# A change to a kernel

A Trainium2 kernel in raw Bass. Each change is traced through the code before it is run; then its result is given, and at the end why.

## The inputs

From the reference program:

~~~python
kernel_name = 'mk_seq_postln_d1_jaxref_r8_4600a5'
~~~

The reference program's inputs, by name, type and shape:

~~~text
L0_attn_x: float32 [4, 1024, 256]
L0_attn_wq: float32 [256, 2048]
L0_attn_wk: float32 [256, 512]
L0_attn_wv: float32 [256, 64]
L0_attn_wo: float32 [256, 256]
L0_ffn_in_gamma: float32 [256]
L0_ffn_in_beta: float32 [256]
L0_ffn_agg_w: float32 [256, 256]
L0_ffn_agg_b: float32 [256]
L0_ffn_pn_gamma: float32 [256]
L0_ffn_pn_beta: float32 [256]
L0_ffn_d1_w: float32 [256, 1024]
L0_ffn_d1_b: float32 [1024]
L0_ffn_d2_w: float32 [1024, 256]
L0_ffn_d2_b: float32 [256]
L0_ffn_bc_w: float32 [256, 256]
L0_ffn_bc_b: float32 [256]
L0_ffn_gate_w: float32 [256, 256]
L0_ffn_gate_b: float32 [256]
L0_ffn_out_gamma: float32 [256]
L0_ffn_out_beta: float32 [256]
~~~

## The kernel

This version passes the check below.

~~~python
from contextlib import ExitStack
import concourse.bass as bass
from concourse import mybir
from concourse.alu_op_type import AluOpType as ALU
P = 128
D = 256
KT = D // P
SEQ, BATCH = 1024, 4
CHUNK = 512
NCH = SEQ * BATCH // CHUNK
NSTORE = BATCH
TILES = CHUNK // P
HEADS, GROUPS, REP = 16, 4, 4
DV = D // HEADS
VW = DV + 1
BLK, FRONT = 64, 32
NBLK = CHUNK // BLK
EXT = BLK + FRONT
KSPLIT = EXT + 3 * BLK
XW = EXT + CHUNK
KEYS = FRONT + 2 * BLK
H = 1024
HT = H // P
STEPS = 4
WQ0, WK0, WV0 = 0, HEADS * P, (HEADS + GROUPS) * P
WALL = WV0 + GROUPS * DV
EPS1, EPS2 = 1e-5, 1e-6
EPILOGUE = {(2, "A"): ["OT0"], (2, "B"): ["OT1"], (3, "A"): ["OP0"], (3, "B"): ["OP1"], (3, "C"): ["BN"],
            (4, "B"): ["NM"], (5, "A"): ["X1T0"], (5, "B"): ["X1T1"], (6, "A"): ["G0"], (6, "B"): ["G1"]}
PREPARE = {(12, "A"): ["XT0"], (12, "B"): ["XT1"], (12, "C"): ["XTE"]}
THOUGHT = ["TN", "TA"] + ["TT", "TH", "TD"] * STEPS + ["TU", "TB", "TC0", "TC1"]
FINAL = ["FA", "FB", "FC", "FD", "FE"]
MISC_JOBS = {"V", "OT0", "OT1", "OP0", "OP1", "X1T0", "X1T1", "G0", "G1", "XT0", "XT1", "XTE"} | set(THOUGHT)
N_EPI, N_PREP, N_THOUGHT = 8, 3, len(THOUGHT)
PROJECT = {(0, "A"): "K", (0, "B"): "E", (1, "A"): 0, (1, "B"): 1, (2, "A"): 2, (3, "A"): 3}
PROJECT_LAST = {(1, "A"): "K", (1, "B"): "E", (2, "A"): 0, (2, "B"): 1, (3, "A"): 2, (3, "B"): 3}
PJOBS = ["K", "E", 0, 1, 2, 3]
THOUGHT_AT = [(6, "A"), (6, "B")] + [(7 + 2 * n + m // 2, "AB"[m % 2]) for n in range(STEPS) for m in range(3)]
THOUGHT_AT += [(14, "C"), (15, "A"), (15, "B"), (15, "C")]
FINAL_AFTER = [0, 1, 2, 4, 5]
def plan(it, kind):
    steps = {(1, "A"): [("V", it)]}
    def add(at, names, arg):
        steps.setdefault(at, []).extend((n, arg) for n in names)
    if kind != "first":
        for at, names in EPILOGUE.items():
            add(at, names, it - 1)
    if kind == "thought":
        for n, name in enumerate(THOUGHT):
            add(THOUGHT_AT[n], [name], n)
    if kind in ("final", "last"):
        for n, name in enumerate(FINAL):
            add((FINAL_AFTER[n], "C"), [name], ("S", it - 5, (it - 5) * 2))
            add((6 + FINAL_AFTER[n], "C"), [name], ("E", it - 1, (it - 5) * 2 + 1))
    if kind == "last":
        for n, name in enumerate(FINAL[:3]):
            add((12 + n, "C"), [name], ("S", 3, 6))
    if kind != "last":
        for at, names in PREPARE.items():
            add(at, names, it + 1)
    return steps
def misc_base(it):
    if isinstance(it, int) and it == 0:
        return N_PREP
    return it * (1 + N_EPI + N_PREP) - N_EPI + N_PREP
def build(nc, x_steps, w_all, wo_t, gate_t, agg_t, bc_t, d1_t, d2_t, d1b_t, vec128, vec4, rope, mask_std,
          mask_edge, ident_bf, ident_f, select, out):
    f32, f32r, bf16 = mybir.dt.float32, mybir.dt.float32r, mybir.dt.bfloat16
    ACT = mybir.ActivationFunctionType
    AX = mybir.AxisListType
    ctx = ExitStack()
    with ctx:
        sb = lambda n, s, d=f32: ctx.enter_context(nc.sbuf_tensor(n, s, d))
        ps = lambda n, s: ctx.enter_context(nc.psum_tensor(n, s, f32))
        sem = lambda n: ctx.enter_context(nc.semaphore(n))
        w_hi, w_lo = sb("w_hi", [P, KT, WALL], f32r), sb("w_lo", [P, KT, WALL], f32r)
        wo_sb, gate_w = sb("wo_sb", [P, KT, D]), sb("gate_w", [P, KT, D])
        agg_w, bc_w = sb("agg_w", [P, KT, D]), sb("bc_w", [P, KT, D])
        d1_w, d2_w, d1_b = sb("d1_w", [P, KT, H]), sb("d2_w", [P, HT, D]), sb("d1_b", [P, HT])
        v128, v4 = sb("v128", [P, 3, D]), sb("v4", [BATCH, 7, D])
        gate_b, out_gamma, out_beta = (v128[:, n, :] for n in range(3))
        in_gamma, in_beta, agg_b, pn_gamma, pn_beta, d2_b, bc_b = (v4[:, n, :] for n in range(7))
        rope_sb = sb("rope_sb", [P, 2, XW])
        std_sb, edge_sb = sb("std_sb", [P, 2 * BLK], bf16), sb("edge_sb", [P, 2, KEYS], bf16)
        id_bf, id_f, sel = sb("id_bf", [P, P], bf16), sb("id_f", [P, P]), sb("sel", [BATCH, BATCH, P])
        x_in = sb("x_in", [P, 1 + TILES, D])
        x_hi, x_lo = sb("x_hi", [P, KT, XW], f32r), sb("x_lo", [P, KT, XW], f32r)
        rope_c, rope_s = sb("rope_c", [P, 2, CHUNK]), sb("rope_s", [P, 2, CHUNK])
        q_sb = sb("q_sb", [P, 2, 2, NBLK, P])
        k_ext, k_sb = sb("k_ext", [P, EXT]), sb("k_sb", [P, 2, NBLK, KEYS])
        v_sb, vf_sb = sb("v_sb", [P, NBLK, GROUPS, VW]), sb("vf_sb", [P, GROUPS, 4 * VW])
        neg_max = sb("neg_max", [P, 4, 2])
        prob = sb("prob", [P, 2, 4, KEYS])
        prob_f = sb("prob_f", [P, 2, 4, FRONT])
        prob_t = sb("prob_t", [P, 2, 5 * P])
        rcp, o_sb = sb("rcp", [P, 2, 4]), sb("o_sb", [P, NBLK, P])
        e_t = sb("e_t", [P, KT, CHUNK])
        y, x1, z = sb("y", [P, TILES, D]), sb("x1", [P, TILES, D]), sb("z", [P, TILES, D])
        store = sb("store", [P, 2, NSTORE, TILES * D])
        stats, mv = sb("stats", [P, TILES, 6]), sb("mv", [P, TILES, 2])
        rstd, half_pow = sb("rstd", [P, 2, TILES]), sb("half_pow", [P, TILES])
        eps1, eps2 = sb("eps1", [P, TILES]), sb("eps2", [P, TILES])
        carry = sb("carry", [1, 1])
        f1 = d1_w[:, 0, :].rearrange("p (t d) -> p t d", t=TILES)
        f2 = d1_w[:, 1, :].rearrange("p (t d) -> p t d", t=TILES)
        fstats, fmv, frstd = sb("fstats", [P, TILES, 6]), sb("fmv", [P, TILES, 2]), sb("frstd", [P, 2, TILES])
        bc_sb = sb("bc_sb", [P, BATCH, D])
        last_x, th = sb("last_x", [BATCH, D]), sb("th", [BATCH, D])
        tn, tst, tmv, trs = sb("tn", [BATCH, D]), sb("tst", [BATCH, 6]), sb("tmv", [BATCH, 2]), sb("trs", [BATCH, 2])
        t_t, hid, hid_g = sb("t_t", [P, KT, BATCH]), sb("hid", [P, HT, BATCH]), sb("hid_g", [P, HT, BATCH])
        stage_w = store[:, :, :, :].rearrange("p a n d -> p (a n d)")[:, 0:KT * WALL].rearrange("p (k n) -> p k n", k=KT)
        pj = [ps(f"pj{n}", [P, 512]) for n in range(2)]
        s_ps = [ps(f"s_ps{n}", [P, 512]) for n in range(2)]
        pt_ps, pf_ps = ps("pt_ps", [P, 512]), ps("pf_ps", [P, 512])
        pv_ps, misc = ps("pv_ps", [P, 512]), ps("misc", [P, 512])
        v_ps = [misc[:, t * GROUPS * DV:(t + 1) * GROUPS * DV] for t in range(TILES + 1)]
        w_loaded, c_loaded, ffn_loaded = [sem(f"w_loaded{k}") for k in range(KT)], sem("c_loaded"), sem("ffn_loaded")
        x_loaded, rope_loaded, edge_loaded, res_loaded = sem("x_loaded"), sem("rope_loaded"), sem("edge_loaded"), sem("res_loaded")
        const_step, const_set, hi_split, w_split = sem("const_step"), sem("const_set"), sem("hi_split"), sem("w_split")
        proj_done, rope_mul, rope_add, k_ready = sem("proj_done"), sem("rope_mul"), sem("rope_add"), sem("k_ready")
        s_done, max_done, exp_done = sem("s_done"), sem("max_done"), sem("exp_done")
        t_done, pt_ready, pv_done, rcp_done, o_ready, front_ready = sem("t_done"), sem("pt_ready"), sem("pv_done"), sem("rcp_done"), sem("o_ready"), sem("front_ready")
        misc_done, misc_read, xhi_ready = sem("misc_done"), sem("misc_read"), sem("xhi_ready")
        bn_done, mv_ready, ve_ready, rstd_ready, x1_ready = sem("bn_done"), sem("mv_ready"), sem("ve_ready"), sem("rstd_ready"), sem("x1_ready")
        tanh_ready, x1_stored, tail_x = sem("tanh_ready"), sem("x1_stored"), sem("tail_x")
        f_gated, f_sum, f_bn, f_mv, f_ve, f_rstd = sem("f_gated"), sem("f_sum"), sem("f_bn"), sem("f_mv"), sem("f_ve"), sem("f_rstd")
        f_norm, f_scaled, f_added, stored = sem("f_norm"), sem("f_scaled"), sem("f_added"), sem("stored")
        th_rows, th_mv, th_ve, th_rstd = sem("th_rows"), sem("th_mv"), sem("th_ve"), sem("th_rstd")
        th_link, gelu_ready = sem("th_link"), sem("gelu_ready")
        S_N, Q_N, P_N = 32, 16, 24
        P_FIRST = len(PJOBS)
        def thought_jobs(kind):
            return N_THOUGHT if kind in ("final", "last", "tail") else 0
        def walk(kind, it, place, state):
            for name, arg in state["steps"].get(place, []):
                idx = state["base"] + state["n"]
                if name in MISC_JOBS:
                    state["n"] += 1
                yield name, arg, idx
        def state_of(it, kind):
            return {"steps": plan(it, kind), "base": misc_base(it) + thought_jobs(kind), "n": 0}
        def columns(what):
            return {"K": (0, KSPLIT), "E": (KSPLIT, XW)}.get(what, (EXT, XW))
        def proj_at(g, j, place):
            table = PROJECT_LAST if g == 3 else PROJECT
            what = table.get((j, place))
            return None if what is None else (6 * g + PJOBS.index(what), what)
        def chunks(eng, body):
            body(0, "first")
            with eng.Fori(1, 4) as it:
                body(it, "store")
            body(4, "thought")
            with eng.Fori(5, 7) as it:
                body(it, "final")
            body(7, "last")
        tail_plan = [(n, ("S", 3, 6)) for n in FINAL[3:]] + [(n, 7) for n in ("OT0", "OT1", "OP0", "OP1", "BN", "NM", "X1T0", "X1T1", "G0", "G1")]
        tail_plan += [(n, ("E", 7, 7)) for n in FINAL]
        def tail_steps():
            idx = misc_base(7) + N_THOUGHT + 1 + N_EPI
            for name, arg in tail_plan:
                yield name, arg, idx
                if name in MISC_JOBS:
                    idx += 1
        thought_over = misc_base(5) + N_THOUGHT
        def sources(src, n):
            if src == "S":
                at = bass.ds(n, 1)
                xs, ts = (store[:, k, at, :].rearrange("p a (t d) -> p (a t) d", t=TILES) for k in range(2))
                return xs, ts, bc_sb[:, at, :]
            return x1[:, :, :], z[:, :, :], bc_sb[:, bass.ds(n - NSTORE, 1), :]
        block = ctx.enter_context(nc.Block())
        @block.sync
        def _(sp):
            def load_x(n):
                sp.dma_start(x_in[0:EXT, 0, :], x_steps[bass.ds(n, 1), 0:EXT, :].rearrange("a p d -> (a p) d")).then_inc(x_loaded, 16)
                sp.dma_start(x_in[:, 1:, :], x_steps[bass.ds(n, 1), EXT:XW, :].rearrange("a (t p) d -> (a p) t d", p=P)).then_inc(x_loaded, 16)
            def load_rope(n, half):
                sp.dma_start(rope_sb[:], rope[bass.ds(half, 1)].rearrange("a p c n -> (a p) c n")).then_inc(rope_loaded, 16)
            def load_edge(half):
                sp.dma_start(edge_sb[:], mask_edge[bass.ds(half, 1)].rearrange("a p u n -> (a p) u n")).then_inc(edge_loaded, 16)
            sp.dma_start(id_f[:], ident_f).then_inc(c_loaded, 16)
            load_x(0)
            sp.dma_start(stage_w[:, 0, :], w_all[:, 0, :]).then_inc(w_loaded[0], 16)
            sp.dma_start(stage_w[:, 1, :], w_all[:, 1, :]).then_inc(w_loaded[1], 16)
            load_rope(0, 0)
            sp.dma_start(id_bf[:], ident_bf).then_inc(c_loaded, 16)
            sp.dma_start(std_sb[:], mask_std).then_inc(c_loaded, 16)
            load_edge(0)
            for dst, src in ((wo_sb, wo_t), (gate_w, gate_t), (agg_w, agg_t), (bc_w, bc_t), (d1_w, d1_t),
                             (d2_w, d2_t), (d1_b, d1b_t), (v128, vec128), (v4, vec4), (sel, select)):
                sp.dma_start(dst[:], src).then_inc(ffn_loaded, 16)
            def body(it, kind):
                base = misc_base(it) + thought_jobs(kind)
                if kind != "last":
                    sp.wait_ge(misc_done, base)
                    load_x(it + 1)
                    sp.wait_ge(rope_mul, it * P_N + P_N)
                    half = {"first": 0, "thought": 1, "final": 1}.get(kind)
                    nxt = half if half is not None else (it + 1) // NSTORE
                    load_rope(it + 1, nxt)
                if kind != "first":
                    sp.wait_ge(x1_ready, it)
                sp.dma_start(y[:], x_steps[bass.ds(it, 1), EXT:XW, :].rearrange("a (t p) d -> (a p) t d", p=P)).then_inc(res_loaded, 16)
                if kind != "last":
                    sp.wait_ge(s_done, it * S_N + 3 * 8 + 2)
                    load_edge(nxt)
            chunks(sp, body)
        @block.tensor
        def _(pe):
            mm = nc.tensor.matmul
            def split_mm(o, w, x):
                for k in range(KT):
                    for n, (a, b) in enumerate(((w_hi, x_hi), (w_hi, x_lo), (w_lo, x_hi))):
                        last = mm(o, w(a, k), x(b, k), start=(k == 0 and n == 0), stop=(k == KT - 1 and n == 2))
                return last
            def project(idx, g, what):
                if not (isinstance(idx, int) and idx < 2):
                    pe.wait_ge(rope_mul, idx - 1)
                bank = pj[PJOBS.index(what) % 2]
                col = (WK0 + g * P) if what in ("K", "E") else WQ0 + (g * REP + what) * P
                lo, hi = columns(what)
                split_mm(bank[:, 0:hi - lo], lambda a, k: a[:, k, col:col + P],
                         lambda b, k: b[:, k, lo:hi]).then_inc(proj_done, 1)
            def scores(it, g, j, pair):
                pe.wait_ge(rope_add, it * P_N + g * P_FIRST + 2 * pair + 4)
                if pair == 0:
                    pe.wait_ge(k_ready, it * GROUPS + g + 1)
                if not (isinstance(it, int) and it == 0 and g == 0 and j == 0):
                    pe.wait_ge(exp_done, it * S_N + g * 8 + 2 * j + pair - 1)
                if j == 0 and pair == 0 and g == 0:
                    pe.wait_ge(edge_loaded, it * 16 + 16)
                bank = s_ps[pair][:, 0:2 * KEYS].rearrange("p (u n) -> p u n", u=2)
                for u in range(2):
                    blk = 2 * j + u
                    mm(bank[:, u, :], q_sb[:, g % 2, pair, blk, :],
                       k_sb[:, g % 2, blk, :], start=(u == 0), stop=False)
                if j == 0:
                    last = mm(bank, id_bf[:], edge_sb[:], start=False, stop=True)
                else:
                    last = mm(bank[:, :, FRONT:], id_bf[:], std_sb[:, None, :].broadcast_to([P, 2, 2 * BLK]), start=False, stop=True)
                last.then_inc(s_done, 1)
            def transposes(quad, par):
                pe.wait_ge(front_ready, quad + 1)
                if not (isinstance(quad, int) and quad == 0):
                    pe.wait_ge(pt_ready, quad)
                for n in range(4):
                    nc.tensor.transpose(pt_ps[:, n * P:(n + 1) * P], prob[:, par, n, FRONT:], id_f[:])
                nc.tensor.transpose(pf_ps[:, 0:P], prob_f[:, par, :, :].rearrange("p n k -> p (n k)"), id_f[:]).then_inc(t_done, 1)
            def values(quad, par, g, j):
                pe.wait_ge(pt_ready, quad + 1)
                if not (isinstance(quad, int) and quad == 0):
                    pe.wait_ge(o_ready, quad)
                mm(pv_ps[:, 0:4 * VW], prob_t[:, par, 4 * P:], vf_sb[:, g, :], start=True, stop=False)
                for n in range(4):
                    last = mm(pv_ps[:, n * VW:(n + 1) * VW], prob_t[:, par, n * P:(n + 1) * P],
                              v_sb[:, 2 * j + n % 2, g, :], start=False, stop=(n == 3))
                last.then_inc(pv_done, 1)
            def to_misc(idx):
                if not (isinstance(idx, int) and idx == 0):
                    pe.wait_ge(misc_read, idx)
            def step(name, arg, idx):
                if name not in MISC_JOBS:
                    return
                to_misc(idx)
                if name == "V":
                    for t in range(TILES + 1):
                        at = EXT + t * P if t < TILES else 0
                        last = split_mm(v_ps[t], lambda a, k: x_hi[:, k, at:at + P] if a is w_hi else x_lo[:, k, at:at + P],
                                        lambda b, k: w_hi[:, k, WV0:WALL] if b is x_hi else w_lo[:, k, WV0:WALL])
                elif name in ("XT0", "XT1", "XTE"):
                    if name == "XT0":
                        pe.wait_ge(x_loaded, arg * 32 + 32)
                    if name == "XTE":
                        for k in range(KT):
                            last = nc.tensor.transpose(misc[:, k * EXT:(k + 1) * EXT], x_in[0:EXT, 0, k * P:(k + 1) * P], id_f[0:EXT, 0:EXT])
                    else:
                        k = int(name[2])
                        for t in range(TILES):
                            last = nc.tensor.transpose(misc[:, t * P:(t + 1) * P], x_in[:, 1 + t, k * P:(k + 1) * P], id_f[:])
                elif name in ("OT0", "OT1"):
                    pe.wait_ge(o_ready, arg * Q_N + Q_N)
                    for u in range(4):
                        last = nc.tensor.transpose(misc[:, u * P:(u + 1) * P], o_sb[:, 4 * int(name[2]) + u, :], id_f[:])
                elif name in ("OP0", "OP1", "G0", "G1"):
                    a, w = int(name[-1]), wo_sb if name[0] == "O" else gate_w
                    for t in range(2):
                        for k in range(KT):
                            last = mm(misc[:, t * D:(t + 1) * D], e_t[:, k, (2 * a + t) * P:(2 * a + t + 1) * P], w[:, k, :],
                                      start=(k == 0), stop=(k == KT - 1))
                elif name in ("X1T0", "X1T1"):
                    pe.wait_ge(x1_ready, arg + 1)
                    k = int(name[3])
                    for t in range(TILES):
                        last = nc.tensor.transpose(misc[:, t * P:(t + 1) * P], x1[:, t, k * P:(k + 1) * P], id_f[:])
                elif name in ("TN", "TT", "TU"):
                    pe.wait_ge(th_rows, {"TN": 1, "TU": 2 + STEPS}.get(name, 2 + (arg - 2) // 3))
                    rows = th if name == "TU" else tn
                    for k in range(KT):
                        last = nc.tensor.transpose(misc[:, k * BATCH:(k + 1) * BATCH], rows[:, k * P:(k + 1) * P], id_f[0:BATCH, 0:BATCH])
                elif name in ("TA", "TB"):
                    for k in range(KT):
                        last = mm(misc[0:BATCH, 0:D], t_t[:, k, :], (agg_w if name == "TA" else bc_w)[:, k, :], start=(k == 0), stop=(k == KT - 1))
                elif name == "TH":
                    for m in range(HT):
                        for k in range(KT):
                            last = mm(misc[:, m * BATCH:(m + 1) * BATCH], d1_w[:, k, m * P:(m + 1) * P], t_t[:, k, :], start=(k == 0), stop=(k == KT - 1))
                elif name == "TD":
                    pe.wait_ge(gelu_ready, (arg - 2) // 3 + 1)
                    for m in range(HT):
                        last = mm(misc[0:BATCH, 0:D], hid_g[:, m, :], d2_w[:, m, :], start=(m == 0), stop=(m == HT - 1))
                else:
                    for b in range(2):
                        last = mm(misc[:, b * D:(b + 1) * D], sel[:, 2 * int(name[2]) + b, :], tn[:, :], start=True, stop=True)
                last.then_inc(misc_done, 1)
            pe.wait_ge(c_loaded, 48)
            for n, name in enumerate(("XT0", "XT1", "XTE")):
                step(name, 0, n)
            pe.wait_ge(misc_read, N_PREP)
            pe.wait_ge(w_split, 2)
            for n, what in enumerate(PJOBS):
                project(n, 0, what)
            pe.wait_ge(ffn_loaded, 160)
            pe.wait_ge(const_set, 1)
            def body(it, kind):
                st = state_of(it, kind)
                x_read = None
                for q in range(Q_N):
                    g, j = q // 4, q % 4
                    quad = it * Q_N + q
                    for pair, place in ((0, "A"), (1, "B")):
                        scores(it, g, j, pair)
                        if pair == 0 and (kind != "first" or q >= 2):
                            if q == 2:
                                pe.wait_ge(misc_read, st["base"] + 1)
                            values(quad - 2, q % 2, (q - 2) % Q_N // 4, (q - 2) % 4)
                        for name, arg, idx in walk(kind, it, (q, place), st):
                            step(name, arg, idx)
                            if name == "XTE":
                                x_read = idx + 1
                        p = proj_at(g, j, place)
                        if p and not (kind == "last" and g == 3):
                            if p[0] == 18:
                                pe.wait_ge(misc_read, x_read)
                            project(P_FIRST + it * P_N + p[0], (g + 1) % 4, p[1])
                        if pair == 0 and (kind != "first" or q >= 1):
                            transposes(quad - 1, (q - 1) % 2)
                    for name, arg, idx in walk(kind, it, (q, "C"), st):
                        step(name, arg, idx)
                        if name == "XTE":
                            x_read = idx + 1
            chunks(pe, body)
            values(NCH * Q_N - 2, 0, 3, 2)
            transposes(NCH * Q_N - 1, 1)
            values(NCH * Q_N - 1, 1, 3, 3)
            for name, arg, idx in tail_steps():
                step(name, arg, idx)
        @block.vector
        def _(dve):
            v = nc.vector
            def rotate(idx, what):
                dve.wait_ge(proj_done, idx + 1)
                if not (isinstance(idx, int) and idx < 2):
                    dve.wait_ge(rope_add, idx - 1)
                par = PJOBS.index(what) % 2
                lo, hi = columns(what)
                n, half = hi - lo, P // 2
                v.tensor_tensor(rope_c[:, par, 0:n], pj[par][:, 0:n], rope_sb[:, 0, lo:hi], ALU.mult)
                v.tensor_tensor(rope_s[half:P, par, 0:n], pj[par][0:half, 0:n], rope_sb[0:half, 1, lo:hi], ALU.mult)
                v.tensor_tensor(rope_s[0:half, par, 0:n], pj[par][half:P, 0:n], rope_sb[half:P, 1, lo:hi], ALU.mult).then_inc(rope_mul, 1)
            def row_max(idx, pair, slot):
                dve.wait_ge(s_done, idx + 1)
                v.tensor_reduce(out=neg_max[:, slot, :], in_=s_ps[pair][:, 0:2 * KEYS].rearrange("p (u n) -> p u n", u=2),
                                axis=AX.X, op=ALU.max, negate=True).then_inc(max_done, 1)
            def normalize(quad, par):
                dve.wait_ge(pv_done, quad + 1)
                units = pv_ps[:, 0:4 * VW].rearrange("p (n e) -> p n e", e=VW)
                v.reciprocal(rcp[:, par, :], units[:, :, DV]).then_inc(rcp_done, 1)
            def normalize_out(quad, par, g, j):
                dve.wait_ge(rcp_done, quad + 1)
                units = pv_ps[:, 0:4 * VW].rearrange("p (r u e) -> p r u e", r=2, e=VW)
                dst = o_sb[:, 2 * j:2 * j + 2, g * 2 * DV:(g + 1) * 2 * DV].rearrange("p u (r d) -> p r u d", r=2)
                v.tensor_tensor(dst, units[:, :, :, 0:DV], rcp[:, par, :].rearrange("p (r u) -> p r u", r=2)[:, :, :, None].broadcast_to([P, 2, 2, DV]),
                                ALU.mult).then_inc(o_ready, 1)
            def layer_norm4(dst, src, st, m, bn, mvs):
                for t in range(TILES):
                    last = v.bn_stats(st[:, t, :], src[:, t, :])
                last.then_inc(bn[0], 1)
                dve.wait_ge(bn[0], bn[1])
                v.memset(carry[:], 0.0)
                for t in range(TILES):
                    last = v.bn_aggr(m[:, t, :], st[:, t, :])
                last.then_inc(mvs, 1)
            def th_norm(rows, gamma, beta, n):
                v.bn_stats(tst[:], rows).then_inc(th_link, 1)
                chain()
                v.bn_aggr(tmv[:], tst[:]).then_inc(th_mv, 1)
                dve.wait_ge(th_rstd, n + 1)
                v.tensor_scalar(out=tn[:], in0=rows, scalar1=tmv[:, 0:1], scalar2=trs[:, 1:2], op0=ALU.subtract, op1=ALU.mult).then_inc(th_link, 1)
                chain()
                v.tensor_tensor(tn[:], tn[:], gamma, ALU.mult).then_inc(th_link, 1)
                chain()
                v.tensor_tensor(tn[:], tn[:], beta, ALU.add).then_inc(th_rows, 1)
            links = [0]
            def chain():
                links[0] += 1
                dve.wait_ge(th_link, links[0])
            def step(name, arg, idx):
                if name in MISC_JOBS and name not in ("OT0", "OT1", "X1T0", "X1T1"):
                    dve.wait_ge(misc_done, idx + 1)
                if name == "V":
                    if not (isinstance(arg, int) and arg == 0):
                        dve.wait_ge(pv_done, arg * Q_N)
                    else:
                        dve.wait_ge(const_set, 1)
                    half, own = P // 2, misc[:, 0:TILES * GROUPS * DV].rearrange("p (t g d) -> p t g d", t=TILES, g=GROUPS)
                    ext = v_ps[TILES].rearrange("p (g d) -> p g d", g=GROUPS)
                    v.tensor_copy(v_sb[:, 1::2, :, 0:DV], own)
                    v.tensor_copy(v_sb[half:P, 0::2, :, 0:DV], own[0:half])
                    v.tensor_copy(v_sb[0:half, 2::2, :, 0:DV], own[half:P, 0:TILES - 1])
                    v.tensor_copy(v_sb[0:half, 0, :, 0:DV], ext[0:half])
                    for n in range(4):
                        last = v.tensor_copy(vf_sb[n * FRONT:(n + 1) * FRONT, :, n * VW:n * VW + DV], ext[BLK:EXT])
                    last.then_inc(misc_read, 1)
                elif name in ("XT0", "XT1", "XTE"):
                    dve.wait_ge(xhi_ready, arg * 3 + ("XT0", "XT1", "XTE").index(name) + 1)
                    if name == "XTE":
                        dst, hi, src = x_lo[:, :, 0:EXT], x_hi[:, :, 0:EXT], misc[:, 0:KT * EXT].rearrange("p (k n) -> p k n", k=KT)
                    else:
                        k = int(name[2])
                        dst, hi, src = x_lo[:, k, EXT:], x_hi[:, k, EXT:], misc[:, :]
                    v.tensor_tensor(dst, src, hi.bitcast(f32), ALU.subtract).then_inc(misc_read, 1)
                elif name in ("OP0", "OP1"):
                    a = int(name[2])
                    if a == 0:
                        dve.wait_ge(res_loaded, arg * 16 + 16)
                    v.tensor_tensor(y[:, 2 * a:2 * a + 2, :], misc[:, :].rearrange("p (t d) -> p t d", t=2), y[:, 2 * a:2 * a + 2, :], ALU.add).then_inc(misc_read, 1)
                    if a == 1:
                        last_res[0] = idx + 1
                elif name == "BN":
                    dve.wait_ge(misc_read, last_res[0])
                    layer_norm4(None, y, stats, mv, (bn_done, arg + 1), mv_ready)
                elif name == "NM":
                    dve.wait_ge(rstd_ready, arg + 1)
                    if not (isinstance(arg, int) and arg == 0):
                        free_x1(arg)
                    for t in range(TILES):
                        last = v.tensor_scalar(out=x1[:, t, :], in0=y[:, t, :], scalar1=mv[:, t, 0:1], scalar2=rstd[:, 1, t:t + 1],
                                               op0=ALU.subtract, op1=ALU.mult)
                    last.then_inc(x1_ready, 1)
                elif name in ("G0", "G1"):
                    a = int(name[1])
                    if a == 0:
                        free_z(arg)
                    v.tensor_tensor(z[:, 2 * a:2 * a + 2, :], misc[:, :].rearrange("p (t d) -> p t d", t=2),
                                    gate_b[:, None, :].broadcast_to([P, 2, D]), ALU.add).then_inc(misc_read, 1)
                elif name in FINAL:
                    final(name, *arg)
                elif name in THOUGHT:
                    thought(name, arg, idx)
            last_res = [0]
            state = {"kind": None}
            def free_x1(arg):
                if state["kind"] in ("store", "thought"):
                    dve.wait_ge(x1_stored, arg * 16)
                else:
                    dve.wait_ge(x1_stored, NSTORE * 16)
                    dve.wait_ge(f_added, (arg - NSTORE) * 2 + 1)
            def free_z(arg):
                if isinstance(arg, int) and arg == 0:
                    return
                dve.wait_ge(tanh_ready, arg * 2)
                if state["kind"] not in ("store", "thought"):
                    dve.wait_ge(f_gated, (arg - NSTORE) * 2 + 1)
            def final(name, src, n, fi):
                xs, ts, b = sources(src, n)
                if name == "FA":
                    if src == "E":
                        dve.wait_ge(tanh_ready, n * 2 + 2)
                    else:
                        dve.wait_ge(tanh_ready, n * 2 + 2)
                    dve.wait_ge(misc_read, thought_over)
                    dve.wait_ge(stored, fi * 16 + 16)
                    v.scalar_tensor_tensor(out=f1, in0=ts, scalar=1.0, in1=b.broadcast_to([P, TILES, D]), op0=ALU.add, op1=ALU.mult).then_inc(f_gated, 1)
                elif name in ("FB", "FD"):
                    first = name == "FB"
                    dve.wait_ge(f_sum if first else f_added, fi + (1 if first else 2))
                    layer_norm4(None, f1 if first else f2, fstats, fmv, (f_bn, 2 * fi + (1 if first else 2)), f_mv)
                else:
                    first = name == "FC"
                    dve.wait_ge(f_rstd, 2 * fi + (1 if first else 2))
                    a, o = (f1, f2) if first else (f2, f1)
                    for t in range(TILES):
                        last = v.tensor_scalar(out=o[:, t, :], in0=a[:, t, :], scalar1=fmv[:, t, 0:1], scalar2=frstd[:, 1, t:t + 1], op0=ALU.subtract, op1=ALU.mult)
                    last.then_inc(f_norm, 1)
            def thought(name, n, idx):
                rows = misc[0:BATCH, 0:D]
                if name in ("TN", "TT", "TU"):
                    v.tensor_copy(t_t[:, :, :], misc[:, 0:KT * BATCH].rearrange("p (k b) -> p k b", k=KT)).then_inc(misc_read, 1)
                elif name == "TA":
                    v.tensor_tensor(th[:], rows, agg_b, ALU.add).then_inc(misc_read, 1)
                    dve.wait_ge(misc_read, idx + 1)
                    th_norm(th[:], pn_gamma, pn_beta, 1)
                elif name == "TH":
                    v.tensor_tensor(hid[:], misc[:, 0:HT * BATCH].rearrange("p (m b) -> p m b", m=HT), d1_b[:, :, None].broadcast_to([P, HT, BATCH]), ALU.add).then_inc(misc_read, 1)
                elif name == "TD":
                    s = (n - 2) // 3
                    v.tensor_tensor(tn[:], rows, d2_b, ALU.add).then_inc(misc_read, 1)
                    dve.wait_ge(misc_read, idx + 1)
                    last = v.tensor_tensor(th[:], th[:], tn[:], ALU.add)
                    if s < STEPS - 1:
                        last.then_inc(th_link, 1)
                        chain()
                        th_norm(th[:], pn_gamma, pn_beta, 2 + s)
                    else:
                        last.then_inc(th_rows, 1)
                elif name == "TB":
                    v.tensor_tensor(tn[:], rows, bc_b, ALU.add).then_inc(misc_read, 1)
                else:
                    a = int(name[2])
                    v.tensor_copy(bc_sb[:, 2 * a:2 * a + 2, :], misc[:, :].rearrange("p (b d) -> p b d", b=2)).then_inc(misc_read, 1)
            v.memset(vf_sb[:], 0.0).then_inc(const_step, 1)
            dve.wait_ge(const_step, 1)
            for n in range(4):
                v.memset(vf_sb[n * FRONT:(n + 1) * FRONT, :, n * VW + DV:(n + 1) * VW], 1.0)
            v.memset(eps1[:], EPS1)
            v.memset(eps2[:], EPS2)
            v.memset(frstd[:], 0.0).then_inc(f_gated, 1)
            v.memset(half_pow[:], -0.5).then_inc(f_added, 1)
            v.memset(carry[:], 0.0).then_inc(stored, 16)
            v.memset(v_sb[:, :, :, DV:VW], 1.0).then_inc(const_set, 1)
            for k in range(KT):
                dve.wait_ge(hi_split, k + 1)
                v.tensor_tensor(w_lo[:, k, :], stage_w[:, k, :], w_hi[:, k, :].bitcast(f32), ALU.subtract).then_inc(w_split, 1)
            for n, name in enumerate(("XT0", "XT1", "XTE")):
                step(name, 0, n)
            dve.wait_ge(rope_loaded, 16)
            for n, what in enumerate(PJOBS):
                rotate(n, what)
            def body(it, kind):
                state["kind"] = kind
                st = state_of(it, kind)
                for q in range(Q_N):
                    g, j = q // 4, q % 4
                    quad = it * Q_N + q
                    for pair, place in ((0, "A"), (1, "B")):
                        row_max(it * S_N + q * 2 + pair, pair, (q * 2 + pair) % 4)
                        if pair == 1 and (kind != "first" or q >= 2):
                            normalize(quad - 2, q % 2)
                            if q == 2 and kind != "first":
                                dve.wait_ge(misc_done, st["base"] + 3)
                            normalize_out(quad - 2, q % 2, (q - 2) % Q_N // 4, (q - 2) % 4)
                        for name, arg, idx in walk(kind, it, (q, place), st):
                            step(name, arg, idx)
                        p = proj_at(g, j, place)
                        if p and not (kind == "last" and g == 3):
                            if p[0] == 18:
                                dve.wait_ge(rope_loaded, it * 16 + 32)
                            rotate(P_FIRST + it * P_N + p[0], p[1])
                    for name, arg, idx in walk(kind, it, (q, "C"), st):
                        step(name, arg, idx)
                    if kind == "thought" and q == THOUGHT_AT[0][0] - 1:
                        dve.wait_ge(tail_x, 16)
                        th_norm(last_x[:], in_gamma, in_beta, 0)
            chunks(dve, body)
            state["kind"] = "tail"
            for n in (2, 1):
                normalize(NCH * Q_N - n, n % 2)
                normalize_out(NCH * Q_N - n, n % 2, 3, 4 - n)
            for name, arg, idx in tail_steps():
                step(name, arg, idx)
        @block.scalar
        def _(act):
            sc = nc.scalar
            def exps(quad, q, pair):
                idx = 2 * quad + pair
                act.wait_ge(max_done, idx + 1)
                if not (isinstance(quad, int) and quad < 2):
                    act.wait_ge(t_done, quad - 1)
                for u in range(2):
                    last = sc.activation(prob[:, q % 2, 2 * pair + u, :], s_ps[pair][:, u * KEYS:(u + 1) * KEYS], ACT.Exp,
                                         bias=neg_max[:, (q * 2 + pair) % 4, u:u + 1], scale=1.0)
                last.then_inc(exp_done, 1)
            def gather_front(quad, q):
                act.wait_ge(exp_done, 2 * quad + 2)
                sc.copy(prob_f[:, q % 2, :, :], prob[:, q % 2, :, 0:FRONT]).then_inc(front_ready, 1)
            def copy_transposed(quad, par):
                act.wait_ge(t_done, quad + 1)
                if not (isinstance(quad, int) and quad < 2):
                    act.wait_ge(pv_done, quad - 1)
                sc.copy(prob_t[:, par, 0:4 * P], pt_ps[:, :])
                sc.copy(prob_t[:, par, 4 * P:], pf_ps[:, 0:P]).then_inc(pt_ready, 1)
            def spread_keys(stage, par):
                act.wait_ge(rope_add, stage * P_FIRST + 2)
                sc.copy(k_sb[:, par, 0, FRONT:FRONT + BLK], k_ext[:, 0:BLK])
                sc.copy(k_sb[:, par, 1:, FRONT:FRONT + BLK], k_sb[:, par, 0:NBLK - 1, FRONT + BLK:])
                sc.copy(k_sb[:, par, :, 0:FRONT], k_ext[:, None, BLK:].broadcast_to([P, NBLK, FRONT])).then_inc(k_ready, 1)
            def step(name, arg, idx, kind):
                if name in ("OT0", "OT1", "X1T0", "X1T1", "XT0", "XT1", "XTE"):
                    act.wait_ge(misc_done, idx + 1)
                if name in ("XT0", "XT1", "XTE"):
                    if name == "XT0" and not (isinstance(arg, int) and arg == 0):
                        act.wait_ge(proj_done, arg * P_N)
                    if name == "XTE":
                        sc.copy(x_hi[:, :, 0:EXT], misc[:, 0:KT * EXT].rearrange("p (k n) -> p k n", k=KT)).then_inc(xhi_ready, 1)
                    else:
                        sc.copy(x_hi[:, int(name[2]), EXT:], misc[:, :]).then_inc(xhi_ready, 1)
                elif name in ("OT0", "OT1"):
                    a = int(name[2])
                    dst = e_t[:, :, a * 4 * BLK:(a + 1) * 4 * BLK].rearrange("p h (u q) -> p h u q", u=4)
                    sc.copy(dst, misc[:, :].rearrange("p (u h q) -> p h u q", u=4, h=2)).then_inc(misc_read, 1)
                elif name in ("X1T0", "X1T1"):
                    sc.copy(e_t[:, int(name[3]), :], misc[:, :]).then_inc(misc_read, 1)
                elif name == "NM" and kind in ("store", "thought"):
                    act.wait_ge(x1_ready, arg + 1)
                    act.dma_start(store[:, 0, bass.ds(arg, 1), :].rearrange("p a d -> p (a d)"),
                                  x1[:, :, :].rearrange("p t d -> p (t d)")).then_inc(x1_stored, 16)
                elif name in ("G0", "G1"):
                    act.wait_ge(misc_read, idx + 1)
                    a = int(name[1])
                    src = z[:, 2 * a:2 * a + 2, :].rearrange("p t d -> p (t d)")
                    dst = src
                    if kind in ("store", "thought"):
                        dst = store[:, 1, bass.ds(arg, 1), a * 2 * D:(a + 1) * 2 * D].rearrange("p a d -> p (a d)")
                    sc.activation(dst, src, ACT.Tanh, scale=0.5).then_inc(tanh_ready, 1)
                elif name == "TH":
                    act.wait_ge(misc_read, idx + 1)
                    sc.activation(hid_g[:], hid[:], ACT.Gelu).then_inc(gelu_ready, 1)
                elif name == "FE":
                    _, n, fi = arg
                    act.wait_ge(f_norm, 2 * fi + 2)
                    act.dma_start(out[bass.ds(n, 1)].rearrange("a (t p) d -> (a p) t d", p=P), f1).then_inc(stored, 16)
            for k in range(KT):
                act.wait_ge(w_loaded[k], 16)
                sc.copy(w_hi[:, k, :], stage_w[:, k, :]).then_inc(hi_split, 1)
            for n, name in enumerate(("XT0", "XT1", "XTE")):
                step(name, 0, n, "first")
            spread_keys(0, 0)
            def body(it, kind):
                st = state_of(it, kind)
                for q in range(Q_N):
                    g, j = q // 4, q % 4
                    quad = it * Q_N + q
                    for pair, place in ((0, "A"), (1, "B")):
                        exps(quad, q, pair)
                        if pair == 1:
                            gather_front(quad, q)
                        for name, arg, idx in walk(kind, it, (q, place), st):
                            step(name, arg, idx, kind)
                        if pair == 0 and not (kind == "first" and q == 0):
                            copy_transposed(quad - 1, (q - 1) % 2)
                        p = proj_at(g, j, place)
                        if p and p[1] == "E" and not (kind == "last" and g == 3):
                            spread_keys(it * GROUPS + g + 1, (g + 1) % 2)
                    for name, arg, idx in walk(kind, it, (q, "C"), st):
                        step(name, arg, idx, kind)
                    if kind == "thought" and q == THOUGHT_AT[0][0] - 2:
                        act.wait_ge(x1_stored, NSTORE * 16)
                        act.dma_start(last_x[:], store[P - 1:P, 0, :, (TILES - 1) * D:]).then_inc(tail_x, 16)
            chunks(act, body)
            copy_transposed(NCH * Q_N - 1, 1)
            for name, arg, idx in tail_steps():
                step(name, arg, idx, "tail")
            act.wait_ge(stored, NCH * 16 + 16)
        @block.gpsimd
        def _(pool):
            gp = nc.gpsimd
            def add(stage, par, what):
                k = PJOBS.index(what)
                pool.wait_ge(rope_mul, stage * P_FIRST + k + 1)
                lo, hi = columns(what)
                c, s = rope_c[:, k % 2, 0:hi - lo], rope_s[:, k % 2, 0:hi - lo]
                if what == "K":
                    if not (isinstance(stage, int) and stage < 2):
                        pool.wait_ge(s_done, (stage - 1) * 8)
                    if not (isinstance(stage, int) and stage == 0):
                        pool.wait_ge(k_ready, stage)
                    gp.tensor_tensor(k_ext[:, :], c[:, 0:EXT], s[:, 0:EXT], ALU.add)
                    c, s = c[:, EXT:], s[:, EXT:]
                    dst = k_sb[:, par, 0:3, FRONT + BLK:]
                elif what == "E":
                    dst = k_sb[:, par, 3:, FRONT + BLK:]
                else:
                    dst = q_sb[:, par, what // 2, :, what % 2 * BLK:(what % 2 + 1) * BLK]
                c, s = (a.rearrange("p (u n) -> p u n", n=BLK) for a in (c, s))
                gp.tensor_tensor(dst, c, s, ALU.add).then_inc(rope_add, 1)
            def inverse_root(var, work, eps, ve, ve_n, done):
                gp.tensor_tensor(work[0], var, eps[0:var.shape[0], 0:var.shape[1]], ALU.add).then_inc(ve, 1)
                pool.wait_ge(ve, ve_n)
                gp.tensor_tensor(work[1], work[0], half_pow[0:work[0].shape[0], 0:work[0].shape[1]], ALU.pow).then_inc(done, 1)
            def th_inverse_root(n):
                pool.wait_ge(th_mv, n + 1)
                inverse_root(tmv[:, 1:2], (trs[:, 0:1], trs[:, 1:2]), eps2, th_ve, n + 1, th_rstd)
            def step(name, arg, idx):
                if name == "BN":
                    pool.wait_ge(mv_ready, arg + 1)
                    inverse_root(mv[:, :, 1], (rstd[:, 0, :], rstd[:, 1, :]), eps1, ve_ready, arg + 1, rstd_ready)
                elif name == "TA":
                    th_inverse_root(1)
                elif name == "TD" and (arg - 2) // 3 < STEPS - 1:
                    th_inverse_root(2 + (arg - 2) // 3)
                elif name in FINAL:
                    src, n, fi = arg
                    xs, _, _ = sources(src, n)
                    if name == "FA":
                        pool.wait_ge(f_gated, fi + 2)
                        if src == "S":
                            pool.wait_ge(x1_stored, n * 16 + 16)
                        gp.tensor_tensor(f1, f1, xs, ALU.add).then_inc(f_sum, 1)
                    elif name in ("FB", "FD"):
                        n = 2 * fi + (1 if name == "FB" else 2)
                        pool.wait_ge(f_mv, n)
                        inverse_root(fmv[:, :, 1], (frstd[:, 0, :], frstd[:, 1, :]), eps2 if name == "FB" else eps1, f_ve, n, f_rstd)
                    elif name == "FC":
                        pool.wait_ge(f_norm, 2 * fi + 1)
                        gp.tensor_tensor(f2, f2, out_gamma[:, None, :].broadcast_to([P, TILES, D]), ALU.mult)
                        gp.tensor_tensor(f1, xs, out_beta[:, None, :].broadcast_to([P, TILES, D]), ALU.add).then_inc(f_scaled, 1)
                        pool.wait_ge(f_scaled, fi + 1)
                        gp.tensor_tensor(f2, f2, f1, ALU.add).then_inc(f_added, 1)
            pool.wait_ge(const_set, 1)
            for what in PJOBS:
                add(0, 0, what)
            def body(it, kind):
                st = state_of(it, kind)
                for q in range(Q_N):
                    g, j = q // 4, q % 4
                    for place in "ABC":
                        for name, arg, idx in walk(kind, it, (q, place), st):
                            step(name, arg, idx)
                        p = proj_at(g, j, place)
                        if p and not (kind == "last" and g == 3):
                            add(it * GROUPS + g + 1, (g + 1) % 2, p[1])
                    if kind == "thought" and q == THOUGHT_AT[0][0] - 1:
                        th_inverse_root(0)
            chunks(pool, body)
            for name, arg, idx in tail_steps():
                step(name, arg, idx)
def kernel(**inputs):
    import numpy as np
    import concourse.bacc as bacc
    from concourse.bass_utils import run_bass_kernel_spmd
    a = {k: np.asarray(v) for k, v in inputs.items()}
    import ml_dtypes
    bf = ml_dtypes.bfloat16
    f = np.float32
    def split_rows(w, tiles):
        return np.ascontiguousarray(w.reshape(tiles, P, -1).transpose(1, 0, 2))
    x = a["L0_attn_x"]
    steps = []
    for it in range(NCH):
        b, c = it % BATCH, 1 - it // BATCH
        prev = max(c * CHUNK - BLK, 0)
        steps.append(np.concatenate([x[b, prev:prev + BLK], x[b, :FRONT], x[b, c * CHUNK:(c + 1) * CHUNK]]))
    order = np.concatenate([np.arange(0, P, 2), np.arange(1, P, 2)])
    wq = a["L0_attn_wq"].reshape(D, HEADS, P)[:, :, order].reshape(D, HEADS * P)
    wk = a["L0_attn_wk"].reshape(D, GROUPS, P)[:, :, order].reshape(D, GROUPS * P)
    w_all = split_rows(np.concatenate([wq, wk, a["L0_attn_wv"]], axis=1), KT)
    wo_t = np.ascontiguousarray(a["L0_attn_wo"].reshape(HEADS // 2, 2, DV, D).transpose(0, 2, 1, 3).reshape(P, 2, D))
    inv = (1.0 / 10000.0 ** (np.arange(0, P, 2)[:P // 2].astype(f) / P))
    ang = np.outer(np.arange(SEQ, dtype=f), inv.astype(f))
    cos, sin = np.cos(ang).T.astype(np.float64), np.sin(ang).T.astype(np.float64)
    scale = float(P) ** -0.25
    rope = np.empty((2, P, 2, XW), f)
    for half in range(2):
        c = 1 - half
        prev = max(c * CHUNK - BLK, 0)
        pos = np.concatenate([np.arange(prev, prev + BLK), np.arange(FRONT), np.arange(c * CHUNK, (c + 1) * CHUNK)])
        rope[half, :, 0] = np.concatenate([cos[:, pos], cos[:, pos]]) * scale
        rope[half, :, 1] = np.concatenate([sin[:, pos], -sin[:, pos]]) * scale
    NEG = -1e30
    i, k = np.arange(BLK)[:, None], np.arange(2 * BLK)[None, :]
    std = np.where((k > i) & (k <= i + BLK), 0.0, NEG)
    edge = np.zeros((2, BLK, 2, KEYS))
    edge[:, :, :, FRONT:] = std[:, None, :]
    edge[1, :, 0, :FRONT + BLK] = NEG
    edge[1, :, 1, :FRONT] = np.where(np.arange(FRONT)[None, :] <= i, 0.0, NEG)
    std2, edge2 = np.concatenate([std, std]).astype(bf), np.concatenate([edge, edge], axis=1).astype(bf)
    select = np.zeros((BATCH, BATCH, P), f)
    for b in range(BATCH):
        select[b, b] = 0.5
    vec = lambda names, n: np.ascontiguousarray(np.broadcast_to(np.stack([a["L0_ffn_" + x] for x in names]), (n, len(names), D)))
    arrays = {
        "x_steps": np.stack(steps), "w_all": w_all, "wo_t": wo_t, "gate_t": split_rows(a["L0_ffn_gate_w"], KT),
        "agg_t": split_rows(a["L0_ffn_agg_w"], KT), "bc_t": split_rows(a["L0_ffn_bc_w"], KT),
        "d1_t": split_rows(a["L0_ffn_d1_w"], KT), "d2_t": split_rows(a["L0_ffn_d2_w"], HT),
        "d1b_t": np.ascontiguousarray(a["L0_ffn_d1_b"].reshape(HT, P).T),
        "vec128": vec(["gate_b", "out_gamma", "out_beta"], P),
        "vec4": vec(["in_gamma", "in_beta", "agg_b", "pn_gamma", "pn_beta", "d2_b", "bc_b"], BATCH),
        "rope": rope, "mask_std": std2, "mask_edge": edge2, "ident_bf": np.eye(P).astype(bf), "ident_f": np.eye(P, dtype=f),
        "select": select,
    }
    nc = bacc.Bacc("TRN2", target_bir_lowering=False, num_devices=1)
    args = [nc.dram_tensor(n, v.shape, mybir.dt.from_np(v.dtype), kind="ExternalInput").ap() for n, v in arrays.items()]
    out = nc.dram_tensor("out", (NCH, CHUNK, D), mybir.dt.float32, kind="ExternalOutput").ap()
    build(nc, *args, out)
    r = run_bass_kernel_spmd(nc, [arrays], core_ids=[0])
    got = r.results[0]["out"]
    return np.ascontiguousarray(got.reshape(2, BATCH, CHUNK, D)[::-1].transpose(1, 0, 2, 3).reshape(BATCH, SEQ, D))
~~~

## The check

Each version is built for the chip and then run in the instruction-level simulator with its race detector on. The run must end, and the outputs must be finite and agree with the reference within bounds. A version can fail by a data race, a semaphore race, a deadlock, NaN or inf, wrong values, a read of memory that it has not written, or a refusal by the build. The simulator fills memory that was never written with NaN and refuses most reads of bytes that still belong to an earlier tile.

## Change 1, to the kernel above

~~~diff
--- before.py
+++ after.py
@@ -27,7 +27,7 @@
 EPS1, EPS2 = 1e-5, 1e-6
 EPILOGUE = {(2, "A"): ["OT0"], (2, "B"): ["OT1"], (3, "A"): ["OP0"], (3, "B"): ["OP1"], (3, "C"): ["BN"],
             (4, "B"): ["NM"], (5, "A"): ["X1T0"], (5, "B"): ["X1T1"], (6, "A"): ["G0"], (6, "B"): ["G1"]}
-PREPARE = {(12, "A"): ["XT0"], (12, "B"): ["XT1"], (12, "C"): ["XTE"]}
+PREPARE = {(11, "B"): ["XT0"], (12, "A"): ["XT1"], (12, "B"): ["XTE"]}
 THOUGHT = ["TN", "TA"] + ["TT", "TH", "TD"] * STEPS + ["TU", "TB", "TC0", "TC1"]
 FINAL = ["FA", "FB", "FC", "FD", "FE"]
 MISC_JOBS = {"V", "OT0", "OT1", "OP0", "OP1", "X1T0", "X1T1", "G0", "G1", "XT0", "XT1", "XTE"} | set(THOUGHT)
@@ -112,7 +112,8 @@
         pj = [ps(f"pj{n}", [P, 512]) for n in range(2)]
         s_ps = [ps(f"s_ps{n}", [P, 512]) for n in range(2)]
         pt_ps, pf_ps = ps("pt_ps", [P, 512]), ps("pf_ps", [P, 512])
-        pv_ps, misc = ps("pv_ps", [P, 512]), ps("misc", [P, 512])
+        pv_bank, misc = ps("pv_bank", [P, 512]), ps("misc", [P, 512])
+        pv_ps = [pv_bank[:, n * 4 * VW:(n + 1) * 4 * VW] for n in range(2)]
         v_ps = [misc[:, t * GROUPS * DV:(t + 1) * GROUPS * DV] for t in range(TILES + 1)]
         w_loaded, c_loaded, ffn_loaded = [sem(f"w_loaded{k}") for k in range(KT)], sem("c_loaded"), sem("ffn_loaded")
         x_loaded, rope_loaded, edge_loaded, res_loaded = sem("x_loaded"), sem("rope_loaded"), sem("edge_loaded"), sem("res_loaded")
@@ -248,11 +249,11 @@
                 nc.tensor.transpose(pf_ps[:, 0:P], prob_f[:, par, :, :].rearrange("p n k -> p (n k)"), id_f[:]).then_inc(t_done, 1)
             def values(quad, par, g, j):
                 pe.wait_ge(pt_ready, quad + 1)
-                if not (isinstance(quad, int) and quad == 0):
-                    pe.wait_ge(o_ready, quad)
-                mm(pv_ps[:, 0:4 * VW], prob_t[:, par, 4 * P:], vf_sb[:, g, :], start=True, stop=False)
+                if not (isinstance(quad, int) and quad < 2):
+                    pe.wait_ge(o_ready, quad - 1)
+                mm(pv_ps[par], prob_t[:, par, 4 * P:], vf_sb[:, g, :], start=True, stop=False)
                 for n in range(4):
-                    last = mm(pv_ps[:, n * VW:(n + 1) * VW], prob_t[:, par, n * P:(n + 1) * P],
+                    last = mm(pv_ps[par][:, n * VW:(n + 1) * VW], prob_t[:, par, n * P:(n + 1) * P],
                               v_sb[:, 2 * j + n % 2, g, :], start=False, stop=(n == 3))
                 last.then_inc(pv_done, 1)
             def to_misc(idx):
@@ -373,11 +374,11 @@
                                 axis=AX.X, op=ALU.max, negate=True).then_inc(max_done, 1)
             def normalize(quad, par):
                 dve.wait_ge(pv_done, quad + 1)
-                units = pv_ps[:, 0:4 * VW].rearrange("p (n e) -> p n e", e=VW)
+                units = pv_ps[par].rearrange("p (n e) -> p n e", e=VW)
                 v.reciprocal(rcp[:, par, :], units[:, :, DV]).then_inc(rcp_done, 1)
             def normalize_out(quad, par, g, j):
                 dve.wait_ge(rcp_done, quad + 1)
-                units = pv_ps[:, 0:4 * VW].rearrange("p (r u e) -> p r u e", r=2, e=VW)
+                units = pv_ps[par].rearrange("p (r u e) -> p r u e", r=2, e=VW)
                 dst = o_sb[:, 2 * j:2 * j + 2, g * 2 * DV:(g + 1) * 2 * DV].rearrange("p u (r d) -> p r u d", r=2)
                 v.tensor_tensor(dst, units[:, :, :, 0:DV], rcp[:, par, :].rearrange("p (r u) -> p r u", r=2)[:, :, :, None].broadcast_to([P, 2, 2, DV]),
                                 ALU.mult).then_inc(o_ready, 1)
~~~

### Trace

1. Diff, in order.
   - `PREPARE`: XT0 moves from (12,A) to (11,B), XT1 from (12,B) to (12,A), XTE from (12,C) to (12,B). Touched: `misc`, `x_hi`, `x_lo`, `xhi_ready`, `misc_done`, `misc_read`.
   - Allocation: `pv_bank` [P,512] replaces `pv_ps`. `pv_ps` becomes two slices of 4*17 = 68 columns, 0:68 and 68:136.
   - `values`: its wait goes from `o_ready >= quad` (skipped for quad 0) to `o_ready >= quad - 1` (skipped for quads 0 and 1). Its outputs go to `pv_ps[par]`.
   - `normalize` and `normalize_out` read `pv_ps[par]`.

2. Are the job indices still the same on every engine? `walk` counts names in place order A, B, C on all engines. In the thought step, (11,B) is m=1 of n=2, so it holds TH and then XT0. (12,A) holds TD and then XT1, and (12,B) holds XTE. The total per step is unchanged, so `misc_base` holds.

3. Does XT0 overwrite x while a projection still reads it? ACT waits `proj_done >= arg*24` with arg = it+1. Six initial projections, 24*it from earlier steps and 18 for g=0,1,2 of this step make 24(it+1). The last of those is g=2, j=3, place A, which is q=11 A, and PE issues it before (11,B). ACT does XT1 and XTE after XT0. `x_lo` is written by DVE only after `xhi_ready`. The V job at (1,A) is older on PE. Closed by `act.wait_ge(proj_done, arg * P_N)`.

4. Is `x_read` set when p[0]==18 is reached? For g=3 the table is `PROJECT_LAST`, where K is at (1,A), so q=13 A. XTE at (12,B) goes through the A/B walk, which sets `x_read = idx + 1`. The wait then has an integer and covers DVE's `x_lo` write. `rope_loaded` is also awaited at 18.

5. Can the moved jobs lock up?
   - At (11,B) PE issues scores(11,1), then TH if present, then XT0 after `misc_read`. DVE has already done row_max(11,1) before its XT0, so ACT's exps(11,1) can run and ACT reaches XT0.
   - The `proj_done` it needs comes from q=11 A, whose `rope_mul` wait names an earlier rotate.
   - At (12,A) ACT waits for PE's XT1 before copy_transposed(11). PE issues XT1 before transposes(11), and values(10) needs only `pt_ready` 11, given at ACT's (11,A).
   - For TH, the gelu precedes XT0 on ACT, and DVE's TH add precedes DVE's XT0. TD's th_norm needs Pool at (12,A), which waits on nothing later.
   
   No cycle appears.

6. Is `x_in` ready earlier? PE's XT0 keeps `x_loaded >= arg*32+32`. The load waits only on `misc_done >= base` at the start of the step. No conflict.

7. Shapes of the new slices: `pv_ps[1]` is columns 68:136 of 512. `pv_ps[par][:, n*VW:(n+1)*VW]` stays inside 68. The rearranges by e=17 give 4, and r=2, u=2. All are fp32 and legal for PE output and DVE input. Both slices lie in one 2 KiB bank (136*4 = 544 bytes).

8. Does `start=True` on one half spoil the other? The PSUM page of the Trainium skill says a first matmul clears the written-bits of the whole bank on the written quadrants, not the data. PE finishes values(k-1) before values(k) starts, so no group is open. Within values(k), the vf matmul sets the bits of its 68 columns and the next four matmuls accumulate. Values stay right.

9. Parity agrees. `values(quad-2, q % 2, ...)` and `normalize(quad-2, q % 2)` use the same half, and the tail uses par 0 for 126 and 1 for 127 in both. Overwriting half par in values(k) needs normalize_out(k-2) finished. That is the (k-1)-th increment of `o_ready`, so the byte-level wait is exact.

10. What keeps values(k) apart from DVE's read of quad k-1 in the other half? First trip, k=1, PE q=3 A.
    - `values` waits `pt_ready >= 2`, with no `o_ready` wait.
    - scores(3,0) waits `exp_done >= 5`, which is exps(2,0), fed by row_max index 4 (q=2, pair 0).
    - DVE's normalize(0) and normalize_out(0) come at q=2 pair 1, after row_max index 5.
    - `pt_ready` 2 is copy_transposed(1), at ACT q=2 A, right after exps(2,0).
    
    None of these waits covers DVE work past row_max index 4.

11. Middle trip, k=20 (it=1, q=6 A). `o_ready >= 19` covers quads 0..18, while quad 19 is read by DVE at q=5 B. scores(6,0) waits for `exp_done` 32+11 = 43, index 42, which is q=5 pair 0. row_max(5,1) precedes normalize(19) and is not covered. In some trips a misc job at B adds order: `to_misc` waits for DVE steps placed after normalize_out. Trips such as q=6 (X1T1 at (5,B) is read by ACT) lack it, and the first step has no jobs around q=3. Rope waits do not help at q=3 either: project at (1,B) of g=0 needs earlier rotates, and `scores(3,0)` needs `rope_add` 4.

12. Tail: values(127,1) needs `o_ready >= 126`, quads 0..125. DVE's normalize(126) and normalize_out(126) may run at that time on half 0. Its `pt_ready` 128 does not depend on them.

13. Does it matter when the bytes are disjoint? The PSUM page says that a TensorE write and a VectorE read in the same bank and quadrant at one time raise a collision even at disjoint columns, and that the guard must be per bank. All 128 partitions are used by both. The old `pe.wait_ge(o_ready, quad)` gave exactly that guard, and the change removes it. The other banks (`s_ps`, `pj`, `pt_ps`, `pf_ps`, `misc`) keep full reader waits.

14. Weighing: the moved transposes, indices and accumulation bits hold. The finding is that PE writes in `pv_bank` for quad k and DVE reads for quad k-1 have nothing between them at k=1 and in other trips such as k=20. Values would agree if the checker looked only at bytes, which is the remaining chance of a pass. The forecast is a PSUM bank conflict reported as a race.

Verdict before the run: it fails with a data race (chance of passing: 21 in 100).

### Result

The version failed with a data race.

~~~text
PsumBankConflict: PSUM bank conflict (core 0): PE WRITE(pv_bank) and the earlier DVE READ(pv_bank) both use PSUM bank 6, partitions 0-31, and nothing orders them: the earlier instruction is DVE instruction #64 and engine PE is only synchronized with DVE instructions through #59.
Prior Instruction I-4158 : DVE Reciprocal wait:S[pv_done]>=1 out=[dt.float32@rcp_set:[[8, 128], [1, 4]]] in=[dt.float32@pv_bank_set+16:[[512, 128], [17, 4]]]  update:S[rcp_done]++1
Current Instruction I-373 :  PE Matmult wait:S[pt_ready]>=2 out=[dt.float32@pv_bank_set+68:[[512, 128], [1, 68]]] in=[dt.float32@vf_sb_set:[[272, 128], [1, 68]], dt.float32@prob_t_set+1152:[[1280, 128], [1, 128]]] start_tensor_calc=True stop_tensor_calc=False tile_size=(128, 128) tile_position=(0, 0) 
~~~

## Why change 1 failed

Another version passed the same check. Against the failing version (the hunks that bear on the fault; one other is left out):

~~~diff
--- before.py
+++ after.py
@@ -112,8 +112,7 @@
         pj = [ps(f"pj{n}", [P, 512]) for n in range(2)]
         s_ps = [ps(f"s_ps{n}", [P, 512]) for n in range(2)]
         pt_ps, pf_ps = ps("pt_ps", [P, 512]), ps("pf_ps", [P, 512])
-        pv_bank, misc = ps("pv_bank", [P, 512]), ps("misc", [P, 512])
-        pv_ps = [pv_bank[:, n * 4 * VW:(n + 1) * 4 * VW] for n in range(2)]
+        pv_ps, misc = ps("pv_ps", [P, 512]), ps("misc", [P, 512])
         v_ps = [misc[:, t * GROUPS * DV:(t + 1) * GROUPS * DV] for t in range(TILES + 1)]
         w_loaded, c_loaded, ffn_loaded = [sem(f"w_loaded{k}") for k in range(KT)], sem("c_loaded"), sem("ffn_loaded")
         x_loaded, rope_loaded, edge_loaded, res_loaded = sem("x_loaded"), sem("rope_loaded"), sem("edge_loaded"), sem("res_loaded")
@@ -249,11 +248,11 @@
                 nc.tensor.transpose(pf_ps[:, 0:P], prob_f[:, par, :, :].rearrange("p n k -> p (n k)"), id_f[:]).then_inc(t_done, 1)
             def values(quad, par, g, j):
                 pe.wait_ge(pt_ready, quad + 1)
-                if not (isinstance(quad, int) and quad < 2):
-                    pe.wait_ge(o_ready, quad - 1)
-                mm(pv_ps[par], prob_t[:, par, 4 * P:], vf_sb[:, g, :], start=True, stop=False)
+                if not (isinstance(quad, int) and quad == 0):
+                    pe.wait_ge(o_ready, quad)
+                mm(pv_ps[:, 0:4 * VW], prob_t[:, par, 4 * P:], vf_sb[:, g, :], start=True, stop=False)
                 for n in range(4):
-                    last = mm(pv_ps[par][:, n * VW:(n + 1) * VW], prob_t[:, par, n * P:(n + 1) * P],
+                    last = mm(pv_ps[:, n * VW:(n + 1) * VW], prob_t[:, par, n * P:(n + 1) * P],
                               v_sb[:, 2 * j + n % 2, g, :], start=False, stop=(n == 3))
                 last.then_inc(pv_done, 1)
             def to_misc(idx):
@@ -374,11 +373,11 @@
                                 axis=AX.X, op=ALU.max, negate=True).then_inc(max_done, 1)
             def normalize(quad, par):
                 dve.wait_ge(pv_done, quad + 1)
-                units = pv_ps[par].rearrange("p (n e) -> p n e", e=VW)
+                units = pv_ps[:, 0:4 * VW].rearrange("p (n e) -> p n e", e=VW)
                 v.reciprocal(rcp[:, par, :], units[:, :, DV]).then_inc(rcp_done, 1)
             def normalize_out(quad, par, g, j):
                 dve.wait_ge(rcp_done, quad + 1)
-                units = pv_ps[par].rearrange("p (r u e) -> p r u e", r=2, e=VW)
+                units = pv_ps[:, 0:4 * VW].rearrange("p (r u e) -> p r u e", r=2, e=VW)
                 dst = o_sb[:, 2 * j:2 * j + 2, g * 2 * DV:(g + 1) * 2 * DV].rearrange("p u (r d) -> p r u d", r=2)
                 v.tensor_tensor(dst, units[:, :, :, 0:DV], rcp[:, par, :].rearrange("p (r u) -> p r u", r=2)[:, :, :, None].broadcast_to([P, 2, 2, DV]),
                                 ALU.mult).then_inc(o_ready, 1)
~~~

`values` now waits `pe.wait_ge(o_ready, quad - 1)`, skipped for quads 0 and 1, on the ground that the two halves of `pv_bank` hold different bytes. Both halves are one PSUM bank.

For quad 1, PE writes columns 68:136. The message prints this as `pv_bank_set+68`, with the wait `pt_ready>=2`. The DVE reciprocal of quad 0, which waits `pv_done>=1`, reads `pv_bank_set+16` with step 17. It stands after row_max index 5. `scores(3,0)` waits for `exp_done` 5, which comes from row_max index 4, and neither its other waits nor `pt_ready` 2 needs anything later from DVE. So PE is ordered with DVE through #59, short of #64.

The rule comes from the message (bank 6, partitions 0-31, "nothing orders them") and from the PSUM page of the Trainium skill: two engines on one bank and quadrant must be ordered, even at disjoint columns.

The cure is `pe.wait_ge(o_ready, quad)`, skipped only for quad 0, which makes quad 1 wait for `normalize_out(0)`. The return to a single `pv_ps` region requires that wait for its bytes as well.

On a chip the page reports an error status, with colliding reads mostly returning wrong data. Harm is possible whenever the two accesses overlap in time; not run here.

The trace in hindsight. Step 10 decided it, with step 13 supplying the bank rule. Its numbers recount: `exp_done` 0+6+0-1 = 5, so index 4, and `pt_ready` 2 is copy_transposed(1). The message names exactly that pair, quad 1's write and quad 0's reciprocal.

Steps 11 and 12 also recount (32+8+4-1 = 43; `o_ready` 126 covers quads 0 to 125), but no run shows those later pairs. The passing version restores the wait that covers them.

No conclusion is shown false. One detail of step 5 is wrong: `values(10)` needs not only `pt_ready` 11 but also `o_ready` 9. That increment comes from `normalize_out(8)` at DVE's (10,B), before XT1, so it adds no cycle.

The printed hunks do not show the `PREPARE` places of the passing version, and one hunk is left out. In the simulator a half-bank layout alone was never tried with the full wait.

To carry over. When a PSUM buffer is split into two halves and the writer's wait is loosened by one turn, check whether the halves share a bank. If they do, and both lie in the same quadrant, the TensorE write still has to wait for the VectorE read of the other half, whatever the columns.
